# Routed-adapter feed-forward, causal polynomial attention, second routed-adapter feed-forward, with residuals

A Trainium2 kernel in raw Bass, and a series of changes to it. Each change is traced through the code, then its result is given.

The kernel keeps all 64 token tiles in the SBUF buffer `m.x` and runs three parts over it: a feed-forward `ff1` in 16 groups of four tiles, an attention `att` over 32 sequences, and a second feed-forward `ff2`. `run_parts` gives each engine its own software pipeline: unrolled steps, a loop of step pairs, then a list `last` in which the closing steps of one part alternate with the opening steps (negative numbers) of the next. PE writes matmul results into PSUM buffers that the parts share, for example `psH[1]` and `psY`, which serve as `psS` in the attention. ACT makes most high halves of the fp16 splits, exponentials and squares, DVE makes low halves, gates and residual sums, and GPSIMD adds `rstd` and masks. Counting semaphores order the engines: most producers raise a count by one per call, and most consumers wait for a number computed from their group or sequence index.

## The inputs

The reference program's inputs, by name, type and shape:

~~~text
L0_attn_x: float32 [32, 256, 128]
L0_attn_Wq: float32 [128, 256]
L0_attn_Wk: float32 [128, 256]
L0_attn_Wv: float32 [128, 128]
L0_attn_Wo: float32 [128, 128]
L0_ffn_W1: float32 [128, 512]
L0_ffn_b1: float32 [512]
L0_ffn_A1: float32 [3, 128, 8]
L0_ffn_B1: float32 [3, 8, 512]
L0_ffn_R1: float32 [128, 3]
L0_ffn_W2: float32 [512, 128]
L0_ffn_b2: float32 [128]
L0_ffn_A2: float32 [3, 512, 8]
L0_ffn_B2: float32 [3, 8, 128]
L0_ffn_R2: float32 [512, 3]
~~~

## The kernel

This version passes the check below. Parts that the changes do not touch are left out, as marked.

~~~python
from contextlib import ExitStack
import concourse.bass as bass
from concourse import mybir
F32 = mybir.dt.float32
F16 = mybir.dt.float16
ALU = mybir.AluOpType
ACT = mybir.ActivationFunctionType
AX = mybir.AxisListType
P = 128
BATCH, LEN, D = 32, 256, 128
TILES = BATCH * LEN // P
GT = 4
GN = GT * P
GROUPS = TILES // GT
HID = 512
HC = HID // P
E, R = 3, 8
ER = E * R
YW = D + ER + E
ZW = ER + E
SB = 32
SK = 3 * SB
X_PIECES = (0, 2), (2, 4), (4, 8), (8, 16)
OUT_PIECES = (0, 4), (4, 8), (8, 12), (12, 15), (15, 16)
LN_EPS = 1e-5
WS = 4.0
HIDDEN = (slice(0, 2), slice(0, 2)), (slice(0, 1), slice(2, 3)), (slice(1, 2), slice(3, 4))
GATE_LINKS = 6
FF1 = 3, GROUPS, (14, -3, 15, -2, 16, -1)
FF1_PE = 3, GROUPS, (14, -2, 15, 16, -1)
ATT = 3, BATCH, (-3, 30, 31, -2, 32, -1, 33)
ATT_ACT = 3, BATCH, (30, -3, 31, -2, 32, -1, 33)
FF2 = 3, GROUPS, (16,)
ST = LEN // P
NH, FD, HD = 16, 16, 8
SW = LEN + P
ATT_EPS = 1e-12
def split(e, hi, lo, src, scale, hi_made, lo_made):
    e.tensor_scalar(hi, src, scale, None, ALU.mult).then_inc(hi_made, 1)
    e.wait_ge(hi_made, 1)
    e.scalar_tensor_tensor(out=lo, in0=src, scalar=scale, in1=hi, op0=ALU.mult, op1=ALU.subtract).then_inc(lo_made, 1)
def wait_alone(e, semaphore, value, started):
    if not isinstance(value, int):
        value = e.to_reg(value)
    e.wait_ge(started, 1)
    e.wait_ge(semaphore, value)
def exists(g, count):
    return not isinstance(g, int) or 0 <= g < count
def run_parts(e, parts):
    def single(part, g):
        step, before = part[0], part[-1]
        if g in before:
            before[g]()
        step(g, g % 2)
    for g in range(-parts[0][1], 0):
        single(parts[0], g)
    for part, following in zip(parts, [*parts[1:], None]):
        step, lead, count, last, _ = part
        pairs = (count - lead - 2) // 2
        for g in range(2):
            single(part, g)
        with e.Fori(1, 1 + pairs) as pair:
            step(2 * pair, 0)
            step(2 * pair + 1, 1)
        for g in range(2 + 2 * pairs, max(last[:2])):
            single(part, g)
        for g in last:
            single(part if g >= 0 else following, g)
class FeedForward:
    def __init__(self, nc, ctx, name, mem):
        sem = lambda what: ctx.enter_context(nc.semaphore(f"{name}_{what}"))
        self.m = mem
        self.stats = sem("stats")
        self.mean_var = sem("mean_var")
        self.pool_chain = sem("pool_chain")
        self.rstd = sem("rstd")
        self.xn = sem("xn")
        self.xT_ps = sem("xT_ps")
        self.xT_hi = sem("xT_hi")
        self.xT_lo = sem("xT_lo")
        self.z2_ps = sem("z2_ps")
        self.z1_ps = sem("z1_ps")
        self.logits = sem("logits")
        self.exps = sem("exps")
        self.gate_chain = sem("gate_chain")
        self.zs = sem("zs")
        self.zsT_ps = sem("zsT_ps")
        self.zsT2 = sem("zsT2")
        self.zsT1 = sem("zsT1")
        self.h_ps = sem("h_ps")
        self.h_hi = sem("h_hi")
        self.h_lo = sem("h_lo")
        self.y_ps = sem("y_ps")
        self.done = sem("done")
    @staticmethod
    def layers(g):
        return slice(0 if exists(g - 1, GROUPS) else 1, 2 if exists(g + 1, GROUPS) else 1)
    def vector(self, e, x_ready, prepare):
        m = self.m
        def stats(g, p, tiles):
            if tiles[0] == 0:
                x_ready(e, g)
            for t in tiles:
                last = e.bn_stats(m.bn[:, p, t, :], m.x[:, bass.ds(g * GN + t * P, P)])
            if tiles[-1] == GT - 1:
                last.then_inc(self.stats, 1)
# ... lines 107 to 111 left out
        def xT_lo(g, p):
            e.wait_ge(self.xT_hi, g + 1)
            e.tensor_tensor(m.xl[:, p, :], m.psT[:, :], m.xh[:, p, :], ALU.subtract).then_inc(self.xT_lo, 1)
        def gates(g, p):
            of = self.layers(g)
            width = of.stop - of.start
# ... lines 118 to 127 left out
            if exists(g + 3, GROUPS):
                stats(g + 3, 1 - p, (0, 1))
            e.wait_ge(self.exps, g + 2)
            e.tensor_reduce(sm, ex, AX.X, ALU.add).then_inc(self.gate_chain, 1)
            for i in range(of.start, of.stop):
# ... lines 133 to 146 left out
                            ALU.subtract).then_inc(self.zs, 1)
        def h_lo(g, i):
            e.wait_ge(self.h_hi, 3 * g + i + 1)
            ps, cs = HIDDEN[i]
            e.scalar_tensor_tensor(out=m.hl[:, cs, :], in0=m.psH[cs.start // 2][:, ps, :], scalar=0.0,
                                   in1=m.hh[:, cs, :], op0=ALU.max, op1=ALU.subtract).then_inc(self.h_lo, 1)
        def residual(g):
            for half in range(2):
                e.wait_ge(self.y_ps, 2 * g + half + 1)
                xg = m.x[:, bass.ds(g * GN + half * 2 * P, 2 * P)].rearrange("p (t d) -> p t d", d=D)
                e.scalar_tensor_tensor(out=xg, in0=m.psY[:, half, :, 0:D], scalar=0.5 / (WS * WS), in1=xg,
                                       op0=ALU.mult, op1=ALU.add).then_inc(self.done, 1)
        def step(g, p):
            if exists(g - 1, GROUPS) or exists(g + 1, GROUPS):
                gates(g, p)
            elif exists(g + 3, GROUPS):
                stats(g + 3, 1 - p, (0, 1))
            if exists(g, GROUPS):
                h_lo(g, 0)
            if exists(g + 3, GROUPS):
                stats(g + 3, 1 - p, (2, 3))
            if exists(g - 1, GROUPS):
                residual(g - 1)
            if exists(g + 3, GROUPS):
                mean_var(g + 3, 1 - p)
            if exists(g, GROUPS):
                h_lo(g, 1)
                h_lo(g, 2)
            if isinstance(g, int) and g < 0:
                prepare(g)
            if exists(g + 2, GROUPS):
                xT_lo(g + 2, p)
        return step
    def scalar(self, e):
        m = self.m
        def norm(g, p):
            e.wait_ge(self.rstd, g + 1)
            for t in range(GT):
                last = e.activation(m.xn[:, t, :], m.x[:, bass.ds(g * GN + t * P, P)], ACT.Identity,
                                    bias=m.nm[:, p, t:t + 1], scale=m.rs[:, p, t:t + 1])
            last.then_inc(self.xn, 1)
        def xT_hi(g, p):
            e.wait_ge(self.xT_ps, g + 1)
            e.activation(m.xh[:, p, :], m.psT[:, :], ACT.Copy).then_inc(self.xT_hi, 1)
        def exps(g):
            of = self.layers(g)
            e.wait_ge(self.logits, g + 2)
            e.activation(m.ex[:, :, of, :], m.lg[:, :, of, :], ACT.Exp, scale=WS ** -2).then_inc(self.exps, 1)
        def zsT2(g):
            e.wait_ge(self.zsT_ps, g + 3)
            for half in range(2):
                tok = slice(half * GN // 2, (half + 1) * GN // 2)
                e.activation(m.zsT2[:, tok], m.psZT[0:SK, tok], ACT.Copy).then_inc(self.zsT2, 1)
        def zsT1(g, p):
            e.wait_ge(self.zsT_ps, g + 1)
            e.activation(m.zsT1[:, p, :], m.psZT[0:SK, GN:2 * GN], ACT.Copy).then_inc(self.zsT1, 1)
        def h_hi(g, i):
            e.wait_ge(self.h_ps, 3 * g + i + 1)
            ps, cs = HIDDEN[i]
            e.activation(m.hh[:, cs, :], m.psH[cs.start // 2][:, ps, :], ACT.Relu).then_inc(self.h_hi, 1)
        def step(g, p):
            if exists(g - 1, GROUPS) or exists(g + 1, GROUPS):
                exps(g)
            if exists(g, GROUPS):
                h_hi(g, 0)
                h_hi(g, 1)
            if exists(g - 1, GROUPS):
                zsT2(g - 1)
            if exists(g + 1, GROUPS):
                zsT1(g + 1, 1 - p)
            if exists(g, GROUPS):
                h_hi(g, 2)
            if exists(g + 2, GROUPS):
                xT_hi(g + 2, p)
            if exists(g + 3, GROUPS):
                norm(g + 3, 1 - p)
        return step
# ... lines 224 to 233 left out
        def step(g, p):
            if exists(g + 3, GROUPS):
                rstd(g + 3, 1 - p)
        return step
    def tensor(self, e):
        m = self.m
        def mm(out, lhsT, rhs, start, stop):
            return e.matmul(out, lhsT, rhs, start=start, stop=stop, skip_group_check=True)
        def xT(g):
            e.wait_ge(self.xn, g + 1)
            if not (isinstance(g, int) and g == 0):
                e.wait_ge(self.xT_lo, g)
            for t in range(GT):
                last = e.transpose(m.psT[:, t * P:(t + 1) * P], m.xn[:, t, :], m.ident32[:, :])
            last.then_inc(self.xT_ps, 1)
        def z1(g, p, opens):
            if opens and g > 0:
                e.wait_ge(self.zs, g)
            if isinstance(g, int) and g == 0:
                e.wait_ge(m.weights, 1)
            for t in range(GT):
                out, tok = m.psR[:, t, 1, 0:ZW], slice(t * P, (t + 1) * P)
                e.wait_ge(self.xT_hi, g + 1)
                mm(out, m.xh[:, p, tok], m.arh[:, :], opens and t % 2 == 0, False)
                mm(out, m.xh[:, p, tok], m.arl[:, :], False, False)
                e.wait_ge(self.xT_lo, g + 1)
                last = mm(out, m.xl[:, p, tok], m.arh[:, :], False, True)
            last.then_inc(self.z1_ps, 1)
        def zsT(g):
            of = self.layers(g)
            e.wait_ge(self.zs, g + 2)
            for i in range(of.start, of.stop):
                for t in range(GT):
                    last = e.transpose(m.psZT[0:SK, i * GN + t * P:i * GN + (t + 1) * P],
                                       m.zs[:, t, i, :, :].rearrange("p k c -> p (k c)"), m.ident16[:, :])
            last.then_inc(self.zsT_ps, 1)
        def hidden(g, p, i):
            if not (isinstance(g, int) and g == 0):
                e.wait_ge(self.h_lo, 3 * (g - 1) + i + 1)
            if i == 0:
                e.wait_ge(self.zsT1, g + 1)
                if isinstance(g, int) and g == 0:
                    e.wait_ge(m.weights, 3)
            for c in range(HIDDEN[i][1].start, HIDDEN[i][1].stop):
                cols, out = slice(c * P, (c + 1) * P), m.psH[c // 2][:, c % 2, :]
                mm(out, m.w1h[:, cols], m.xh[:, p, :], True, False)
                mm(out, m.w1l[:, cols], m.xh[:, p, :], False, False)
                mm(out, m.w1h[:, cols], m.xl[:, p, :], False, False)
                last = mm(out, m.b1s[:, cols], m.zsT1[:, p, :], False, True)
            last.then_inc(self.h_ps, 1)
        def second(g, i):
            e.wait_ge(self.h_lo, 3 * g + i + 1)
            if isinstance(g, int) and g == 0:
                e.wait_ge(m.weights, 5)
            for half in range(2):
                if i == 0 and not (isinstance(g, int) and g == 0):
                    e.wait_ge(self.done, 2 * g - 1 + half)
                for c in range(HIDDEN[i][1].start, HIDDEN[i][1].stop):
                    for t in (2 * half, 2 * half + 1):
                        out, tok = m.psY[:, half, t % 2, 0:YW], slice(t * P, (t + 1) * P)
                        mm(out, m.hh[:, c, tok], m.w2h[:, c, :], c == 0 and t % 2 == 0, False)
                        mm(out, m.hh[:, c, tok], m.w2l[:, c, :], False, False)
                        last = mm(out, m.hl[:, c, tok], m.w2h[:, c, :], False, c == HC - 1)
            if i == 2:
                last.then_inc(self.z2_ps, 1)
        def adapters2(g):
            for half in range(2):
                e.wait_ge(self.zsT2, 2 * g + half + 1)
                for t in (2 * half, 2 * half + 1):
                    last = mm(m.psY[:, half, t % 2, 0:D], m.zsT2[:, t * P:(t + 1) * P], m.b2s[:, :], False, True)
                last.then_inc(self.y_ps, 1)
        def step(g, p):
            if exists(g, GROUPS):
                hidden(g, p, 0)
                hidden(g, p, 1)
            if exists(g - 1, GROUPS) or exists(g + 1, GROUPS):
                zsT(g)
            if exists(g, GROUPS):
                hidden(g, p, 2)
            if exists(g - 1, GROUPS):
                adapters2(g - 1)
            if exists(g + 2, GROUPS):
                xT(g + 2)
            if exists(g, GROUPS):
                second(g, 0)
                second(g, 1)
                second(g, 2)
            if exists(g + 2, GROUPS):
                z1(g + 2, p, opens=not exists(g, GROUPS))
        return step
class Attention:
    def __init__(self, nc, ctx, name, mem):
        sem = lambda what: ctx.enter_context(nc.semaphore(f"{name}_{what}"))
        self.m = mem
        self.stats = sem("stats")
        self.mean_var = sem("mean_var")
        self.pool_chain = sem("pool_chain")
        self.rstd = sem("rstd")
        self.xn = sem("xn")
        self.xT_ps = sem("xT_ps")
        self.xT_hi = sem("xT_hi")
        self.xT_lo = sem("xT_lo")
        self.qk_ps = sem("qk_ps")
        self.qk_hi = sem("qk_hi")
        self.qk_lo = sem("qk_lo")
        self.hi_again = sem("hi_again")
        self.stack_ps = sem("stack_ps")
        self.stacks = sem("stacks")
        self.v_ps = sem("v_ps")
        self.v_hi = sem("v_hi")
        self.v_lo = sem("v_lo")
        self.s_ps = sem("s_ps")
        self.squares = sem("squares")
        self.masked = sem("masked")
        self.sums_ps = sem("sums_ps")
        self.sums = sem("sums")
        self.ytok_ps = sem("ytok_ps")
        self.y_chain = sem("y_chain")
        self.y = sem("y")
        self.yT_ps = sem("yT_ps")
        self.yT_hi = sem("yT_hi")
        self.yT_lo = sem("yT_lo")
        self.out_ps = sem("out_ps")
        self.done = sem("done")
    def vector(self, e):
        m = self.m
        def tile(b, t):
            return m.x[:, bass.ds(b * LEN + t * P, P)]
        def stats(b):
            for t in range(ST):
                last = e.bn_stats(m.bn[:, 0, t, :], tile(b, t))
            last.then_inc(self.stats, 1)
# ... lines 366 to 378 left out
        def xT_lo(b, p):
            e.wait_ge(self.xT_hi, b + 1)
            e.tensor_tensor(m.axl[:, p, :], m.psT[:, 0:LEN], m.axh[:, p, :], ALU.subtract).then_inc(self.xT_lo, 1)
# ... lines 382 to 385 left out
        def hi_again(b, which):
            e.wait_ge(self.qk_hi, 2 * b + 2)
            e.tensor_copy(m.qk[:, :, which, :, 2 - which, :], m.qk[:, :, which, :, 0, :]).then_inc(self.hi_again, 1)
# ... lines 389 to 392 left out
        def v_lo(b, p):
            e.wait_ge(self.v_hi, b + 1)
            e.tensor_tensor(m.vl[:, p, :, :, 0:HD], m.psV, m.vh[:, p, :, :, 0:HD], ALU.subtract).then_inc(self.v_lo, 1)
        def normalise(b):
            n = b * 2
            e.wait_ge(self.ytok_ps, b + 1)
            e.tensor_scalar(m.den[:, :, :], m.psYt[:, :, :, HD], 2 * WS * ATT_EPS, None, ALU.add).then_inc(self.y_chain, 1)
            e.wait_ge(self.y_chain, n + 1)
            e.reciprocal(m.den[:, :, :], m.den[:, :, :]).then_inc(self.y_chain, 1)
            e.wait_ge(self.y_chain, n + 2)
            e.tensor_tensor(m.yn[:, :, :, :], m.psYt[:, :, :, 0:HD],
                            m.den[:, :, :].unsqueeze(3).broadcast_to([P, ST, NH, HD]), ALU.mult).then_inc(self.y, 1)
        def yT_lo(b):
            e.wait_ge(self.yT_hi, b + 1)
            e.tensor_tensor(m.yl[:, :], m.psT[:, 0:LEN], m.yh[:, :], ALU.subtract).then_inc(self.yT_lo, 1)
        def residual(b):
            e.wait_ge(self.out_ps, b + 1)
            xb = m.x[:, bass.ds(b * LEN, LEN)]
            e.scalar_tensor_tensor(out=xb, in0=m.psT[:, LEN:2 * LEN], scalar=1.0 / WS, in1=xb, op0=ALU.mult,
                                   op1=ALU.add).then_inc(self.done, 1)
        def step(b, p):
            prev, nxt, nxt2, nxt3 = (exists(b + k, BATCH) for k in (-1, 1, 2, 3))
            if exists(b - 2, BATCH):
                residual(b - 2)
            if nxt:
                qk_lo(b + 1, 0)
                qk_lo(b + 1, 1)
                hi_again(b + 1, 0)
                hi_again(b + 1, 1)
            if nxt3:
                stats(b + 3)
            if nxt2:
                xT_lo(b + 2, p)
            if nxt3:
                mean_var(b + 3)
            if prev:
                normalise(b - 1)
            if nxt:
                v_lo(b + 1, 1 - p)
                stack(b + 1, 1 - p, 0, 0)
                stack(b + 1, 1 - p, 0, 1)
            if prev:
                yT_lo(b - 1)
            if nxt:
                stack(b + 1, 1 - p, 1, 0)
            if nxt3:
                norm(b + 3)
            if nxt:
                stack(b + 1, 1 - p, 1, 1)
        return step
    def scalar(self, e):
        m = self.m
        def square(b, k, first):
            e.wait_ge(self.s_ps, 8 * b + k + 1)
            if not first:
                e.wait_ge(self.sums_ps, 4 * (b - 1) + k // 2 + 1)
            e.activation(m.G[:, k, :, :], m.psS[k % 2][:, :, 0:SW], ACT.Square, bias=1.0,
                         scale=0.25 / (WS * WS)).then_inc(self.squares, 1)
        def sums(b, half):
            e.wait_ge(self.sums_ps, 4 * b + 2 * half + 2)
            e.activation(m.YT[:, half, :], m.psU[:, half, :], ACT.Copy).then_inc(self.sums, 1)
        def xT_hi(b, p):
            e.wait_ge(self.xT_ps, b + 1)
            e.activation(m.axh[:, p, :], m.psT[:, 0:LEN], ACT.Copy).then_inc(self.xT_hi, 1)
        def v_hi(b, p):
            e.wait_ge(self.v_ps, b + 1)
            for t in range(ST):
                e.activation(m.vf[:, p, t, :, :, 0:HD], m.psV[:, t, :, :].rearrange("p (u r) c -> p u r c", r=2),
                             ACT.Copy)
            e.activation(m.vh[:, p, :, :, 0:HD], m.psV, ACT.Copy).then_inc(self.v_hi, 1)
        def qk_hi(b, t):
            e.wait_ge(self.qk_ps, 2 * b + t + 1)
            e.activation(m.qk[:, t, :, :, 0, :], m.psQK[:, t, :, :, :], ACT.Copy).then_inc(self.qk_hi, 1)
        def yT_hi(b):
            e.wait_ge(self.yT_ps, b + 1)
            e.activation(m.yh[:, :], m.psT[:, 0:LEN], ACT.Copy).then_inc(self.yT_hi, 1)
        def step(b, p):
            prev, main, nxt, nxt2 = (exists(b + k, BATCH) for k in (-1, 0, 1, 2))
            zero = isinstance(b, int) and b == 0
            if nxt:
                qk_hi(b + 1, 0)
                qk_hi(b + 1, 1)
            if main:
                square(b, 0, zero)
                square(b, 1, zero)
            if prev:
                sums(b - 1, 1)
            if nxt2:
                xT_hi(b + 2, p)
            if main:
                square(b, 2, zero)
                square(b, 3, zero)
            if nxt:
                v_hi(b + 1, 1 - p)
            if main:
                square(b, 4, zero)
                square(b, 5, zero)
                sums(b, 0)
            if prev:
                yT_hi(b - 1)
            if main:
                square(b, 6, zero)
                square(b, 7, zero)
        return step
# ... lines 497 to 510 left out
        def step(b, p):
            main = exists(b, BATCH)
            if main:
                for k in range(4):
                    mask(b, k)
            if exists(b + 3, BATCH):
                rstd(b + 3)
            if main:
                for k in range(4, NH // 2):
                    mask(b, k)
        return step
    def tensor(self, e):
        m = self.m
        def mm(out, lhsT, rhs, start, stop, **kw):
            return e.matmul(out, lhsT, rhs, start=start, stop=stop, skip_group_check=True, **kw)
        def xT(b, free):
            e.wait_ge(self.xn, b + 1)
            if free:
                e.wait_ge(self.done, b - 3)
            for t in range(ST):
                last = e.transpose(m.psT[:, t * P:(t + 1) * P], m.xn[:, t, :], m.ident32[:, :])
            last.then_inc(self.xT_ps, 1)
        def v(b, p, tokens, free):
            e.wait_ge(self.xT_lo, b + 2 if tokens else b + 1)
            if free:
                e.wait_ge(self.done, b - 2)
            for t in range(ST):
                out, tok = m.psT[:, LEN + t * P:LEN + (t + 1) * P], slice(t * P, (t + 1) * P)
# ... lines 539 to 542 left out
        def project(b, p, t, stacks):
            e.wait_ge(self.xT_lo, b + 1)
            if stacks:
                e.wait_ge(self.stacks, 4 * (b - 1) + t + 3)
            out, tok = m.psH[0][:, t, :], slice(t * P, (t + 1) * P)
            mm(out, m.axh[:, p, tok], m.wqkh[:, :], True, False)
            mm(out, m.axh[:, p, tok], m.wqkl[:, :], False, False)
            mm(out, m.axl[:, p, tok], m.wqkh[:, :], False, True).then_inc(self.qk_ps, 1)
        def stack(b, which, half):
            if which == 0:
# ... lines 553 to 560 left out
            last.then_inc(self.stack_ps, 1)
        def scores(b, p, k, first):
            if k >= 2 or not first:
                e.wait_ge(self.squares, 8 * b + k - 1)
            if k % 4 == 0:
                e.wait_ge(self.stacks, 4 * b + 3 + k // 4)
            for h in range(2):
                rows = slice(64 * h, 64 * h + 64)
                for kt, (n0, c0) in enumerate(((0, 0), (P, LEN))):
                    last = mm(m.psS[k % 2][:, h, c0:c0 + LEN - n0], m.stack[1][rows, p, k, kt * P:(kt + 1) * P],
                              m.stack[0][rows, p, k, n0:LEN], kt == 0, kt == 1, tile_position=(64 * h, 0))
            last.then_inc(self.s_ps, 1)
        def head_sums(b, p, j, free):
# ... lines 574 to 580 left out
            out = m.psU[:, j // 2, :]
            for kt, n0, c0 in ((0, 0, 0), (1, P, LEN)):
                for i in range(4):
                    v = m.vf[:, p, kt, 4 * (j // 2) + i, :, :].rearrange("p r c -> p (r c)")
                    last = mm(out[32 * i:32 * i + 32, n0:LEN], v[:, 32 * (j % 2):32 * (j % 2) + 32],
                              m.G[:, 2 * j + i // 2, i % 2, c0:c0 + LEN - n0], kt == 0 and j % 2 == 0,
                              kt == 1 and j % 2 == 1, tile_position=(0, 32 * i))
            last.then_inc(self.sums_ps, 1)
        def ytok(b, p, projected, stacked):
            e.wait_ge(self.sums, 2 * b + 2)
            if projected:
                e.wait_ge(self.qk_lo, 2 * b + 6)
            elif stacked:
                e.wait_ge(self.stacks, 4 * b + 8)
            for t in range(ST):
                for j in range(2):
                    mm(m.psYf[:, t, j, :], m.YT[:, j, t * P:(t + 1) * P], m.ident32[:, :], j == 0, False,
                       is_transpose=True)
                for kt in range(t + 1):
                    upto = m.ones_tri[:, (t - kt) * P:(t - kt + 1) * P]
                    for vv in (m.vh, m.vl):
                        last = mm(m.psYt[:, t, :, 0:HD + 1], upto, vv[:, p, kt, :, :], False, kt == t)
            last.then_inc(self.ytok_ps, 1)
        def yT(b, v_there):
            e.wait_ge(self.y, b + 1)
            if v_there:
                e.wait_ge(self.v_lo, b + 3)
            else:
                e.wait_ge(self.done, b)
            for t in range(ST):
                last = e.transpose(m.psT[:, t * P:(t + 1) * P], m.yn[:, t, :, :].rearrange("p h c -> p (h c)"),
                                   m.ident32[:, :])
            last.then_inc(self.yT_ps, 1)
        def output(b):
            e.wait_ge(self.yT_lo, b + 1)
            for t in range(ST):
                out, tok = m.psT[:, LEN + t * P:LEN + (t + 1) * P], slice(t * P, (t + 1) * P)
                mm(out, m.yh[:, tok], m.woh[:, :], t == 0, False)
                mm(out, m.yh[:, tok], m.wol[:, :], False, False)
                last = mm(out, m.yl[:, tok], m.woh[:, :], False, True)
            last.then_inc(self.out_ps, 1)
        def begin():
            project(0, 0, 0, False)
            project(0, 0, 1, False)
            xT(1, False)
        def step(b, p):
            prev, main, nxt, nxt2 = (exists(b + k, BATCH) for k in (-1, 0, 1, 2))
            zero, begun = (isinstance(b, int) and b == k for k in (0, -1))
            if nxt and not begun:
                project(b + 1, 1 - p, 0, main)
                project(b + 1, 1 - p, 1, main)
            if exists(b - 2, BATCH):
                output(b - 2)
            if main:
                scores(b, p, 0, zero)
                scores(b, p, 1, zero)
            if prev:
                head_sums(b - 1, 1 - p, 3, True)
            if main:
                scores(b, p, 2, zero)
            if nxt2 and not begun:
                xT(b + 2, not (isinstance(b, int) and b < 2))
            if main:
                scores(b, p, 3, zero)
            if prev:
                ytok(b - 1, 1 - p, nxt, main)
            if main:
                head_sums(b, p, 0, not zero)
            if nxt:
                v(b + 1, 1 - p, nxt2, not (isinstance(b, int) and b < 2))
            if main:
                scores(b, p, 4, zero)
            if nxt:
                if prev:
                    e.wait_ge(self.y, b)
                stack(b + 1, 0, 0)
                stack(b + 1, 0, 1)
            if main:
                scores(b, p, 5, zero)
                head_sums(b, p, 1, not zero)
            if prev:
                yT(b - 1, nxt)
            if nxt:
                stack(b + 1, 1, 0)
                stack(b + 1, 1, 1)
            if main:
                scores(b, p, 6, zero)
                scores(b, p, 7, zero)
                head_sums(b, p, 2, not zero)
# ... lines 670 to 672 left out
def program(nc, x, Wq, Wk, Wv, Wo, W1, b1, A1, B1, R1, W2, b2, A2, B2, R2, out):
    with ExitStack() as ctx:
        m = Memory()
        def sb(name, shape, dt):
            return ctx.enter_context(nc.sbuf_tensor(name, shape, dt))
        def ps(name, shape, dt=F32):
            return ctx.enter_context(nc.psum_tensor(name, shape, dt))
        def sem(name):
            return ctx.enter_context(nc.semaphore(name))
# ... lines 682 to 728 left out
        m.den = sb("den", [P, ST, NH], F32)
        m.yn = sb("yn", [P, ST, NH, HD], F32)
        m.yh, m.yl = sb("yh", [P, LEN], F16), sb("yl", [P, LEN], F16)
        m.psH = [ps(f"psH{i}", [P, 2, GN]) for i in two]
# ... lines 733 to 740 left out
        m.psYf = m.psH[0][:, :, 0:2 * P].rearrange("p t (j c) -> p t j c", c=P)
        m.psYt = m.psH[0][:, :, 0:2 * P].rearrange("p t (h c) -> p t h c", c=16)
        m.psS = [m.psH[1][:, :, :], m.psY[:, :, :, :].rearrange("p a b n -> p a (b n)")]
        m.psV = m.psT[:, LEN:2 * LEN].rearrange("p (t h c) -> p t h c", h=NH, c=HD)
        m.psU = bank[:, :].rearrange("p (j n) -> p j n", n=LEN)
        x_in = [sem(f"x_in{i}") for i in range(len(X_PIECES))]
        routing_in, first_in, second_in, att_in = (sem(f"{n}_in") for n in ("routing", "first", "second", "att"))
        consts = sem("consts")
        ident16 = sem("ident16_made")
        pads = sem("pads")
        m.started = sem("started")
        hi_made = [sem(f"hi_made{i}") for i in range(3)]
        stack_chain = [sem(f"stack_chain{i}") for i in range(2)]
        m.weights = sem("weights")
        att_prep = sem("att_prep")
        stored = sem("stored")
        ff1 = FeedForward(nc, ctx, "ff1", m)
        att = Attention(nc, ctx, "att", m)
        ff2 = FeedForward(nc, ctx, "ff2", m)
        block = ctx.enter_context(nc.Block())
        @block.sync
        def _(sp):
            xt = x.rearrange("b l d -> (b l) d").rearrange("(t p) d -> p t d", p=P)
            xs = m.x[:, :].rearrange("p (t d) -> p t d", d=D)
            def load_x(i):
                tiles = slice(GT * X_PIECES[i][0], GT * X_PIECES[i][1])
                sp.dma_start(xs[:, tiles, :], xt[:, tiles, :]).then_inc(x_in[i], 16)
            load_x(0)
            sp.dma_start(ar_in[:, 0:ER].rearrange("p (e r) -> p e r", r=R), A1.rearrange("e d r -> d e r")).then_inc(routing_in, 16)
            sp.dma_start(ar_in[:, ER:ZW], R1).then_inc(routing_in, 16)
            sp.dma_start(w1_in[:, :], W1).then_inc(first_in, 16)
            sp.wait_ge(consts, 3)
            for k in range(3):
                sp.dma_start(b1_in[k * SB:k * SB + ER, :], B1.rearrange("e r h -> (e r) h")).then_inc(first_in, 16)
                sp.dma_start(b1_in[k * SB + ER:k * SB + ER + 1, :], b1.rearrange("(a n) -> a n", a=1)).then_inc(first_in, 16)
            load_x(1)
            sp.dma_start(w2_in[:, :, 0:D], W2.rearrange("(c p) d -> p c d", p=P)).then_inc(second_in, 16)
            for c in range(HC):
                rows = slice(c * P, (c + 1) * P)
                sp.dma_start(w2_in[:, c, D:D + ER].rearrange("p (e r) -> p e r", r=R),
                             A2[:, rows, :].rearrange("e d r -> d e r")).then_inc(second_in, 16)
            sp.dma_start(w2_in[:, :, D + ER:YW], R2.rearrange("(c p) e -> p c e", p=P)).then_inc(second_in, 16)
            for k in range(3):
                sp.dma_start(b2_in[k * SB:k * SB + ER, :], B2.rearrange("e r h -> (e r) h")).then_inc(second_in, 16)
                sp.dma_start(b2_in[k * SB + ER:k * SB + ER + 1, :], b2.rearrange("(a n) -> a n", a=1)).then_inc(second_in, 16)
            for i in range(2, len(X_PIECES)):
                load_x(i)
            for w, c0 in ((Wq, 0), (Wk, NH * FD)):
                for j in range(NH // 8):
                    cols = slice(j * 8 * FD, (j + 1) * 8 * FD)
                    for r in range(2):
                        sp.dma_start(aw_in[:, c0 + cols.start:c0 + cols.stop].rearrange(
                            "p (r i c) -> p r i c", r=2, c=FD)[:, r, :, :],
                            w[:, cols].rearrange("p (i r c) -> p i r c", r=2, c=FD)[:, :, r, :]).then_inc(att_in, 16)
            for w, c0 in ((Wv, 2 * NH * FD), (Wo, 2 * NH * FD + D)):
                sp.dma_start(aw_in[:, c0:c0 + w.shape[1]], w).then_inc(att_in, 16)
            ot = out.rearrange("b l d -> (b l) d").rearrange("(t p) d -> p t d", p=P)
            for g0, g1 in OUT_PIECES:
                tiles = slice(GT * g0, GT * g1)
                sp.wait_ge(ff2.done, 2 * g1)
                sp.dma_start(ot[:, tiles, :], xs[:, tiles, :]).then_inc(stored, 16)
            sp.wait_ge(stored, 16 * len(OUT_PIECES))
        ROUTING_DMAS, FIRST_DMAS, SECOND_DMAS, ATT_DMAS = 2, 1 + 6, 2 + HC + 6, 2 * NH // 4 + 2
        @block.gpsimd
        def _(pool):
            pool.memset(b1_in[:, :], 0.0).then_inc(consts, 1)
            pool.memset(b2_in[:, :], 0.0).then_inc(consts, 1)
            pool.memset(m.neg_half[:, :], -0.5).then_inc(consts, 1)
            pool.memset(m.ident32[:, :], 0.0).then_inc(consts, 1)
            pool.memset(row_scale[:, 0:1], 1.0 / (R * WS)).then_inc(consts, 1)
            pool.memset(row_scale[:, 1:2], 1.0 / R).then_inc(consts, 1)
            pool.wait_ge(consts, 6)
            pool.affine_select(out=m.ident32[:, :], in_=m.ident32[:, :], compare_op=ALU.not_equal, fill=1.0, base=0,
                               pattern=[[-1, P]], channel_multiplier=1).then_inc(consts, 1)
            n = 7
            for k in range(3):
                for layer in range(2):
                    pool.wait_ge(consts, n)
                    pool.affine_select(out=row_scale[:, layer:layer + 1], in_=row_scale[:, layer:layer + 1],
                                       compare_op=ALU.not_equal, fill=WS ** (layer + 1), base=-(k * SB + ER),
                                       pattern=[[0, 1]], channel_multiplier=1).then_inc(consts, 1)
                    n += 1
            def attention_masks():
                pool.memset(m.ones_tri[:, :], 1.0).then_inc(att_prep, 1)
                for which in two:
                    pool.memset(m.qk[:, :, which, :, 3, :], 0.0).then_inc(att_prep, 1)
                pool.wait_ge(att_prep, 3)
                pool.affine_select(out=m.ones_tri[:, :], in_=m.ones_tri[:, :], compare_op=ALU.is_ge, fill=0.0, base=0,
                                   pattern=[[1, LEN]], channel_multiplier=-1).then_inc(att_prep, 1)
            def attention_pads():
                pool.memset(m.vf[:, :, :, :, :, :], 0.0).then_inc(att_prep, 1)
                pool.wait_ge(att_prep, 5)
                for t in range(ST):
                    pool.memset(m.vf[:, :, t, :, :, HD:HD + 1], WS).then_inc(att_prep, 1)
                pool.memset(m.vh[:, :, :, :, HD:HD + 1], WS).then_inc(att_prep, 1)
                pool.memset(m.vl[:, :, :, :, HD:HD + 1], 0.0).then_inc(att_prep, 1)
            def attention_weights_hi():
                pool.wait_ge(att_in, 16 * ATT_DMAS)
                pool.tensor_scalar(aw_sc[:, :], aw_in[:, :], WS, None, ALU.mult).then_inc(att_prep, 1)
                pool.tensor_scalar(m.awh[:, :], aw_in[:, :], WS, None, ALU.mult).then_inc(att_prep, 1)
            def attention_weights_lo():
                pool.wait_ge(att_prep, 11)
                pool.tensor_tensor(m.awl[:, :], aw_sc[:, :], m.awh[:, :], ALU.subtract).then_inc(att_prep, 1)
            run_parts(pool, [(ff1.gpsimd(pool), *FF1, {0: attention_masks, 1: attention_pads, 12: attention_weights_hi,
                                                       13: attention_weights_lo}),
                             (att.gpsimd(pool), *ATT, {}),
                             (ff2.gpsimd(pool), *FF2, {})])
        CONSTS, ATT_PREP = 13, 12
        @block.vector
        def _(dve):
            dve.memset(m.zs[:, :, :, :, :], 0.0).then_inc(pads, 1)
            dve.wait_ge(pads, 1)
            dve.memset(m.ve[:, :], 0.0).then_inc(m.started, 1)
            for i in two:
                dve.memset(m.zs[:, :, i, 0:3:2, ER:ER + 1], 1.0).then_inc(pads, 1)
            dve.wait_ge(pads, 3)
            def stack_weights(src, sc, st, layer, chain):
                dve.tensor_scalar(sc[:, :], src[:, :], row_scale[:, layer:layer + 1], None, ALU.mult).then_inc(chain, 1)
                dve.wait_ge(chain, 1)
                dve.tensor_copy(st[:, :], sc[:, :]).then_inc(chain, 1)
                dve.wait_ge(chain, 2)
                lo = slice(2 * SB, SK)
                dve.tensor_tensor(st[lo, :], sc[lo, :], st[lo, :], ALU.subtract).then_inc(m.weights, 1)
            def prepare(g):
                if g == -3:
                    dve.wait_ge(routing_in, 16 * ROUTING_DMAS)
                    split(dve, m.arh[:, :], m.arl[:, :], ar_in[:, :], WS * WS, hi_made[0], m.weights)
                if g == -2:
                    dve.wait_ge(first_in, 16 * FIRST_DMAS)
                    dve.wait_ge(consts, CONSTS)
                    split(dve, m.w1h[:, :], m.w1l[:, :], w1_in[:, :], WS, hi_made[1], m.weights)
                    stack_weights(b1_in, b1_sc, m.b1s, 0, stack_chain[0])
                if g == -1:
                    dve.wait_ge(second_in, 16 * SECOND_DMAS)
                    split(dve, m.w2h[:, :, :], m.w2l[:, :, :], w2_in[:, :, :], WS, hi_made[2], m.weights)
                    stack_weights(b2_in, b2_sc, m.b2s, 1, stack_chain[1])
            def x_ready(e, g):
                for i, (g0, g1) in enumerate(X_PIECES):
                    if not isinstance(g, int) or g0 <= g < g1:
                        e.wait_ge(x_in[i], 16)
            def sequences_ready(e, g):
                e.wait_ge(att.done, 2 * g + 2 if isinstance(g, int) else BATCH)
            run_parts(dve, [
                (ff1.vector(dve, x_ready, prepare), *FF1, {}),
                (att.vector(dve), *ATT, {
                    -3: lambda: dve.wait_ge(ff1.done, 2 * 2),
                    -1: lambda: dve.wait_ge(att_prep, ATT_PREP),
                    0: lambda: dve.wait_ge(ff1.done, 2 * GROUPS)}),
                (ff2.vector(dve, sequences_ready, lambda g: None), *FF2, {})])
        @block.scalar
        def _(act):
            act.wait_ge(consts, 7)
            act.activation(m.ident16[:, :], m.ident32[:, :], ACT.Copy).then_inc(ident16, 1)
            run_parts(act, [
                (ff1.scalar(act), *FF1, {}),
                (att.scalar(act), *ATT_ACT, {-1: lambda: act.wait_ge(att_prep, ATT_PREP)}),
                (ff2.scalar(act), *FF2, {})])
        @block.tensor
        def _(pe):
            pe.wait_ge(consts, 7)
            pe.wait_ge(ident16, 1)
            att_step, begin_attention = att.tensor(pe)
            def begin():
                pe.wait_ge(att_prep, ATT_PREP)
                begin_attention()
            def first_tokens():
                pe.wait_ge(att.yT_lo, BATCH - 1)
                pe.wait_ge(att.squares, 8 * BATCH)
            run_parts(pe, [
                (ff1.tensor(pe), *FF1_PE, {GROUPS: begin}),
                (att_step, *ATT, {0: lambda: pe.wait_ge(ff1.done, 2 * GROUPS)}),
                (ff2.tensor(pe), *FF2, {-2: first_tokens,
                                        -1: lambda: pe.wait_ge(att.yT_lo, BATCH),
                                        0: lambda: pe.wait_ge(att.done, BATCH)})])
_INS = ["L0_attn_x", "L0_attn_Wq", "L0_attn_Wk", "L0_attn_Wv", "L0_attn_Wo", "L0_ffn_W1", "L0_ffn_b1", "L0_ffn_A1",
        "L0_ffn_B1", "L0_ffn_R1", "L0_ffn_W2", "L0_ffn_b2", "L0_ffn_A2", "L0_ffn_B2", "L0_ffn_R2"]
def kernel(**inputs):
    import numpy as np
    from concourse import bacc
    from concourse.bass_utils import run_bass_kernel_spmd
    nc = bacc.Bacc("TRN2", target_bir_lowering=False, num_devices=1)
    arrays, args = {}, []
    for name in _INS:
        a = np.ascontiguousarray(inputs[name])
        arrays[f"in_{name}"] = a
        args.append(nc.dram_tensor(f"in_{name}", a.shape, mybir.dt.from_np(a.dtype), kind="ExternalInput").ap())
    args.append(nc.dram_tensor("out_x", (BATCH, LEN, D), F32, kind="ExternalOutput").ap())
# ... lines 928 to 930 left out
~~~

## The check

Each version is built for the chip and then run in the instruction-level simulator with its race detector on. The run must end, and the outputs must be finite and agree with the reference within bounds. A version can fail by a data race (a PSUM bank conflict among them), a semaphore race, a deadlock, NaN or inf, wrong values, a read of memory that it has not written, or a refusal by the build. The simulator fills memory that was never written with NaN and refuses most reads of bytes that still belong to an earlier tile.

## Change 1, to the kernel above

~~~diff
--- before.py
+++ after.py
@@ -20,7 +20,7 @@
 ZW = ER + E
 SB = 32
 SK = 3 * SB
-X_PIECES = (0, 2), (2, 4), (4, 8), (8, 16)
+X_PIECES = (0, 1), (1, 2), (2, 4), (4, 8), (8, 16)
 OUT_PIECES = (0, 4), (4, 8), (8, 12), (12, 15), (15, 16)
 LN_EPS = 1e-5
 WS = 4.0
@@ -67,9 +67,10 @@
         for g in last:
             single(part if g >= 0 else following, g)
 class FeedForward:
-    def __init__(self, nc, ctx, name, mem):
+    def __init__(self, nc, ctx, name, mem, gates_apart):
         sem = lambda what: ctx.enter_context(nc.semaphore(f"{name}_{what}"))
         self.m = mem
+        self.gates_apart = gates_apart
         self.stats = sem("stats")
         self.mean_var = sem("mean_var")
         self.pool_chain = sem("pool_chain")
@@ -156,8 +157,11 @@
                 xg = m.x[:, bass.ds(g * GN + half * 2 * P, 2 * P)].rearrange("p (t d) -> p t d", d=D)
                 e.scalar_tensor_tensor(out=xg, in0=m.psY[:, half, :, 0:D], scalar=0.5 / (WS * WS), in1=xg,
                                        op0=ALU.mult, op1=ALU.add).then_inc(self.done, 1)
+        self.first_gates = lambda: gates(-1, 1)
         def step(g, p):
-            if exists(g - 1, GROUPS) or exists(g + 1, GROUPS):
+            if isinstance(g, int) and g == -1 and self.gates_apart:
+                pass
+            elif exists(g - 1, GROUPS) or exists(g + 1, GROUPS):
                 gates(g, p)
             elif exists(g + 3, GROUPS):
                 stats(g + 3, 1 - p, (0, 1))
@@ -204,8 +208,11 @@
             e.wait_ge(self.h_ps, 3 * g + i + 1)
             ps, cs = HIDDEN[i]
             e.activation(m.hh[:, cs, :], m.psH[cs.start // 2][:, ps, :], ACT.Relu).then_inc(self.h_hi, 1)
+        self.first_exps = lambda: exps(-1)
         def step(g, p):
-            if exists(g - 1, GROUPS) or exists(g + 1, GROUPS):
+            if isinstance(g, int) and g == -1 and self.gates_apart:
+                pass
+            elif exists(g - 1, GROUPS) or exists(g + 1, GROUPS):
                 exps(g)
             if exists(g, GROUPS):
                 h_hi(g, 0)
@@ -754,9 +761,9 @@
         m.weights = sem("weights")
         att_prep = sem("att_prep")
         stored = sem("stored")
-        ff1 = FeedForward(nc, ctx, "ff1", m)
+        ff1 = FeedForward(nc, ctx, "ff1", m, gates_apart=False)
         att = Attention(nc, ctx, "att", m)
-        ff2 = FeedForward(nc, ctx, "ff2", m)
+        ff2 = FeedForward(nc, ctx, "ff2", m, gates_apart=True)
         block = ctx.enter_context(nc.Block())
         @block.sync
         def _(sp):
@@ -768,12 +775,13 @@
             load_x(0)
             sp.dma_start(ar_in[:, 0:ER].rearrange("p (e r) -> p e r", r=R), A1.rearrange("e d r -> d e r")).then_inc(routing_in, 16)
             sp.dma_start(ar_in[:, ER:ZW], R1).then_inc(routing_in, 16)
+            load_x(1)
             sp.dma_start(w1_in[:, :], W1).then_inc(first_in, 16)
             sp.wait_ge(consts, 3)
             for k in range(3):
                 sp.dma_start(b1_in[k * SB:k * SB + ER, :], B1.rearrange("e r h -> (e r) h")).then_inc(first_in, 16)
                 sp.dma_start(b1_in[k * SB + ER:k * SB + ER + 1, :], b1.rearrange("(a n) -> a n", a=1)).then_inc(first_in, 16)
-            load_x(1)
+            load_x(2)
             sp.dma_start(w2_in[:, :, 0:D], W2.rearrange("(c p) d -> p c d", p=P)).then_inc(second_in, 16)
             for c in range(HC):
                 rows = slice(c * P, (c + 1) * P)
@@ -783,7 +791,7 @@
             for k in range(3):
                 sp.dma_start(b2_in[k * SB:k * SB + ER, :], B2.rearrange("e r h -> (e r) h")).then_inc(second_in, 16)
                 sp.dma_start(b2_in[k * SB + ER:k * SB + ER + 1, :], b2.rearrange("(a n) -> a n", a=1)).then_inc(second_in, 16)
-            for i in range(2, len(X_PIECES)):
+            for i in range(3, len(X_PIECES)):
                 load_x(i)
             for w, c0 in ((Wq, 0), (Wk, NH * FD)):
                 for j in range(NH // 8):
@@ -885,7 +893,8 @@
                 (att.vector(dve), *ATT, {
                     -3: lambda: dve.wait_ge(ff1.done, 2 * 2),
                     -1: lambda: dve.wait_ge(att_prep, ATT_PREP),
-                    0: lambda: dve.wait_ge(ff1.done, 2 * GROUPS)}),
+                    0: lambda: dve.wait_ge(ff1.done, 2 * GROUPS),
+                    BATCH: lambda: ff2.first_gates()}),
                 (ff2.vector(dve, sequences_ready, lambda g: None), *FF2, {})])
         @block.scalar
         def _(act):
@@ -893,7 +902,9 @@
             act.activation(m.ident16[:, :], m.ident32[:, :], ACT.Copy).then_inc(ident16, 1)
             run_parts(act, [
                 (ff1.scalar(act), *FF1, {}),
-                (att.scalar(act), *ATT_ACT, {-1: lambda: act.wait_ge(att_prep, ATT_PREP)}),
+                (att.scalar(act), *ATT_ACT, {
+                    -1: lambda: act.wait_ge(att_prep, ATT_PREP),
+                    BATCH: lambda: ff2.first_exps()}),
                 (ff2.scalar(act), *FF2, {})])
         @block.tensor
         def _(pe):
~~~

The first piece of `x` is loaded as two DMAs, and the second feed-forward's `gates(-1, 1)` and `exps(-1)` run just before the attention's step `BATCH` instead of in step -1. Two things are to be checked: whether every semaphore that `first_gates` and `first_exps` wait on is reached by work queued ahead on each engine, and whether each `x_in` semaphore covers the groups `x_ready` assigns to it.

`first_gates` calls `gates(-1, 1)` and `first_exps` calls `exps(-1)`, with `p` = `-1 % 2` = 1, and the new test removes both calls from step -1. Each moves across one step of its queue, 32. On DVE that step holds `residual(30)`, `normalise(31)` and `yT_lo(31)`, on ACT `sums(31, 1)` and `yT_hi(31)`; all raise attention counts only. PE's entry -2 stands ahead of 32, so `z1(0, ...)` is queued; its gate `first_tokens` asks `att.yT_lo` 31 and `att.squares` 256, both supplied by steps up to 31. Its `xT_hi` and `xT_lo` counts of 1 come from step -2 on ACT and DVE. `stats(2, 0, (0, 1))` asks `att.done` 6, and steps up to 31 give 30. `gates(-1, 1)` also awaits `exps` 1, which `first_exps` raises ahead of step 32 on ACT. Nothing awaited lies in the step passed over.

`x_in` has one semaphore for each of five pieces. `load_x(0)`, `load_x(1)`, `load_x(2)` and `range(3, 5)` issue each once, with 16. `x_ready` sends group 0 to `x_in[0]`, group 1 to `x_in[1]`, groups 2 and 3 to `x_in[2]`; with a loop register it waits for all five.

Verdict: it passes the check.

Result: the version passed the check.

## Change 2, on top of change 1

~~~diff
--- before.py
+++ after.py
@@ -20,7 +20,7 @@
 ZW = ER + E
 SB = 32
 SK = 3 * SB
-X_PIECES = (0, 1), (1, 2), (2, 4), (4, 8), (8, 16)
+X_PIECES = (0, 2), (2, 4), (4, 8), (8, 16)
 OUT_PIECES = (0, 4), (4, 8), (8, 12), (12, 15), (15, 16)
 LN_EPS = 1e-5
 WS = 4.0
@@ -277,7 +277,7 @@
         def hidden(g, p, i):
             if not (isinstance(g, int) and g == 0):
                 e.wait_ge(self.h_lo, 3 * (g - 1) + i + 1)
-            if i == 0:
+            if i == 0 or isinstance(g, int) and g == 0:
                 e.wait_ge(self.zsT1, g + 1)
                 if isinstance(g, int) and g == 0:
                     e.wait_ge(m.weights, 3)
@@ -312,7 +312,8 @@
         def step(g, p):
             if exists(g, GROUPS):
                 hidden(g, p, 0)
-                hidden(g, p, 1)
+                if not (isinstance(g, int) and g == 0):
+                    hidden(g, p, 1)
             if exists(g - 1, GROUPS) or exists(g + 1, GROUPS):
                 zsT(g)
             if exists(g, GROUPS):
@@ -321,6 +322,8 @@
                 adapters2(g - 1)
             if exists(g + 2, GROUPS):
                 xT(g + 2)
+            if isinstance(g, int) and g == -1:
+                hidden(0, 0, 1)
             if exists(g, GROUPS):
                 second(g, 0)
                 second(g, 1)
@@ -775,13 +778,12 @@
             load_x(0)
             sp.dma_start(ar_in[:, 0:ER].rearrange("p (e r) -> p e r", r=R), A1.rearrange("e d r -> d e r")).then_inc(routing_in, 16)
             sp.dma_start(ar_in[:, ER:ZW], R1).then_inc(routing_in, 16)
-            load_x(1)
             sp.dma_start(w1_in[:, :], W1).then_inc(first_in, 16)
             sp.wait_ge(consts, 3)
             for k in range(3):
                 sp.dma_start(b1_in[k * SB:k * SB + ER, :], B1.rearrange("e r h -> (e r) h")).then_inc(first_in, 16)
                 sp.dma_start(b1_in[k * SB + ER:k * SB + ER + 1, :], b1.rearrange("(a n) -> a n", a=1)).then_inc(first_in, 16)
-            load_x(2)
+            load_x(1)
             sp.dma_start(w2_in[:, :, 0:D], W2.rearrange("(c p) d -> p c d", p=P)).then_inc(second_in, 16)
             for c in range(HC):
                 rows = slice(c * P, (c + 1) * P)
@@ -791,7 +793,7 @@
             for k in range(3):
                 sp.dma_start(b2_in[k * SB:k * SB + ER, :], B2.rearrange("e r h -> (e r) h")).then_inc(second_in, 16)
                 sp.dma_start(b2_in[k * SB + ER:k * SB + ER + 1, :], b2.rearrange("(a n) -> a n", a=1)).then_inc(second_in, 16)
-            for i in range(3, len(X_PIECES)):
+            for i in range(2, len(X_PIECES)):
                 load_x(i)
             for w, c0 in ((Wq, 0), (Wk, NH * FD)):
                 for j in range(NH // 8):
~~~

`X_PIECES` returns to four pieces, and group 0's `hidden(0, 0, 1)` moves from step 0 into step -1 with its own waits on `zsT1` and `weights`. Two things are to be checked: whether the count of `h_ps` that each `h_hi(0, i)` awaits implies the `psH` columns it reads are written, and whether `psH[1]` is free of the attention's scores when the second feed-forward writes it early.

`hidden` raises `h_ps` once per call, and `h_hi(0, i)` waits `3 * g + i + 1`, that is 1, 2 and 3. PE's calls for group 0 now come as i = 1 in step -1, then i = 0 and i = 2 in step 0. Count 1 stands for chunk 2 in `psH[1]`, count 2 for chunks 0 and 1 in `psH[0]`, count 3 for chunk 3. `h_hi(0, 1)` and `h_hi(0, 2)` are still covered. `h_hi(0, 0)` is not: it passes at count 1, which step -1 has already given, and reads all of `psH[0]`. `hidden(0, 0, 0)` writes `psH[0]` with eight matmuls in step 0, and only the last of them raises `h_ps`, to 2.

In the second feed-forward, PE's step -1 comes after step -2, whose `first_tokens` waits `att.squares` 256 = 8 * 32. Every `square` has then read `psS[0]`, which is `psH[1]`, so the early write finds it free.

The break is in the first feed-forward: ACT's Relu reads the banks of `psH[0]` while PE is still writing chunks 0 and 1, with no count between them.

Verdict: it fails with a data race.

Result: the version failed with a data race.

~~~text
PsumBankConflict: PSUM bank conflict (core 0): Activation READ(psH0) and the earlier PE WRITE(psH0) both use PSUM bank 0, partitions 0-31, and nothing orders them: the earlier instruction is PE instruction #44 and engine Activation is only synchronized with PE instructions through #40. Two engines may not access one 2048-byte PSUM bank within the same 32-partition quadrant at the same time, reads included and whether or not their bytes overlap (here partitions 0-127 on PE and 0-127 on Activation): the bank is one single-ported RAM per partition and the hardware does not arbitrate. On trn2 the NEFF runs to completion and NRT reports TRAINIUM_NC_ERROR_TYPE_PSUM_COLLISION (NRT_EXEC_COMPLETED_WITH_ERR, code 1004), a colliding read can return corrupted data and a colliding Activation or DVE write is mostly dropped; measured for every pairing of a PE write, an Activation read or write and a DVE read or write in one block, clean across quadrants and across banks. Order the two with a semaphore wait, or put them on different banks. (neuron-cc's scheduler fences such pairs, in a pass concourse does not run; Tile serializes the accesses to each PSUM bank.)
[cut]
~~~

## Change 3, on top of change 1

This one passes the check and is taken as given; a later change starts from it.

~~~diff
--- before.py
+++ after.py
@@ -26,11 +26,11 @@
 WS = 4.0
 HIDDEN = (slice(0, 2), slice(0, 2)), (slice(0, 1), slice(2, 3)), (slice(1, 2), slice(3, 4))
 GATE_LINKS = 6
-FF1 = 3, GROUPS, (14, -3, 15, -2, 16, -1)
-FF1_PE = 3, GROUPS, (14, -2, 15, 16, -1)
-ATT = 3, BATCH, (-3, 30, 31, -2, 32, -1, 33)
-ATT_ACT = 3, BATCH, (30, -3, 31, -2, 32, -1, 33)
-FF2 = 3, GROUPS, (16,)
+FF1 = 3, GROUPS, (GROUPS - 2, -3, GROUPS - 1, -2, GROUPS, -1)
+FF1_PE = 3, GROUPS, (GROUPS - 2, -2, GROUPS - 1, GROUPS, -1)
+ATT = 3, BATCH, (-3, BATCH - 2, BATCH - 1, -2, BATCH, -1, BATCH + 1)
+ATT_ACT = 3, BATCH, (BATCH - 2, -3, BATCH - 1, -2, BATCH, -1, BATCH + 1)
+FF2 = 3, GROUPS, (GROUPS,)
 ST = LEN // P
 NH, FD, HD = 16, 16, 8
 SW = LEN + P
@@ -633,12 +633,15 @@
         def step(b, p):
             prev, main, nxt, nxt2 = (exists(b + k, BATCH) for k in (-1, 0, 1, 2))
             zero, begun = (isinstance(b, int) and b == k for k in (0, -1))
+            if zero:
+                scores(b, p, 0, zero)
+                scores(b, p, 1, zero)
             if nxt and not begun:
                 project(b + 1, 1 - p, 0, main)
                 project(b + 1, 1 - p, 1, main)
             if exists(b - 2, BATCH):
                 output(b - 2)
-            if main:
+            if main and not zero:
                 scores(b, p, 0, zero)
                 scores(b, p, 1, zero)
             if prev:
~~~

## Change 4, on top of change 3

~~~diff
--- before.py
+++ after.py
@@ -606,7 +606,7 @@
                 for kt in range(t + 1):
                     upto = m.ones_tri[:, (t - kt) * P:(t - kt + 1) * P]
                     for vv in (m.vh, m.vl):
-                        last = mm(m.psYt[:, t, :, 0:HD + 1], upto, vv[:, p, kt, :, :], False, kt == t)
+                        last = mm(m.psYt[:, t, :, 0:HD + 1], upto, vv[:, p, kt, :, 0:HD + 1], False, kt == t)
             last.then_inc(self.ytok_ps, 1)
         def yT(b, v_there):
             e.wait_ge(self.y, b + 1)
@@ -633,15 +633,12 @@
         def step(b, p):
             prev, main, nxt, nxt2 = (exists(b + k, BATCH) for k in (-1, 0, 1, 2))
             zero, begun = (isinstance(b, int) and b == k for k in (0, -1))
-            if zero:
-                scores(b, p, 0, zero)
-                scores(b, p, 1, zero)
             if nxt and not begun:
                 project(b + 1, 1 - p, 0, main)
                 project(b + 1, 1 - p, 1, main)
             if exists(b - 2, BATCH):
                 output(b - 2)
-            if main and not zero:
+            if main:
                 scores(b, p, 0, zero)
                 scores(b, p, 1, zero)
             if prev:
~~~

The moving operand of the value matmuls in `ytok` is sliced to `0:HD + 1`, and the first two `scores` calls of step 0 return to their place after `project`. Two things are to be checked: whether the sliced `vh` and `vl` still match the columns of `psYt` that are written, and whether `project(1, ...)` can complete its `xT_lo` and `stacks` waits with no `scores` issued before it.

`psYt[:, t, :, 0:HD + 1]` addresses 16 heads of 9 columns, 144 in all, and `vv[:, p, kt, :, 0:HD + 1]` supplies 16 times 9, also 144. Columns 0 to 7 are written by `v_hi` for `vh` and by `v_lo` for `vl`. Column 8 is set by `attention_pads` to `WS` and 0.0, and PE awaited `att_prep` 12 in `begin`. Operand and output match column for column, including column `HD`, which `normalise` reads as the denominator.

`project(1, 1 - p, t, main)` waits `xT_lo` 2 and `stacks` 3, then 4. `xT_lo(1, ...)` is in DVE's step -1 and needs `xT_hi` 2 from ACT's step -1, which needs `xT_ps` 2 from `xT(1, False)` in `begin`. The four `stack` calls for sequence 0 stand in step -1 on PE and on DVE. All of this is queued before step 0, and the first `square`, which consumes scores, comes only in ACT's step 0 behind `qk_hi(1, 1)`. The following `scores(0, p, 0, zero)` asks `stacks` 3, already passed at 4, and `ff1.done` 32 has freed `psS`.

Verdict: it passes the check.

Result: the version passed the check.

## Change 5, on top of change 1

~~~diff
--- before.py
+++ after.py
@@ -321,6 +321,8 @@
                 adapters2(g - 1)
             if exists(g + 2, GROUPS):
                 xT(g + 2)
+            if isinstance(g, int) and g == -1:
+                hidden(0, 0, 1)
             if exists(g, GROUPS):
                 second(g, 0)
                 second(g, 1)
@@ -633,12 +635,15 @@
         def step(b, p):
             prev, main, nxt, nxt2 = (exists(b + k, BATCH) for k in (-1, 0, 1, 2))
             zero, begun = (isinstance(b, int) and b == k for k in (0, -1))
+            if zero:
+                scores(b, p, 0, zero)
+                scores(b, p, 1, zero)
             if nxt and not begun:
                 project(b + 1, 1 - p, 0, main)
                 project(b + 1, 1 - p, 1, main)
             if exists(b - 2, BATCH):
                 output(b - 2)
-            if main:
+            if main and not zero:
                 scores(b, p, 0, zero)
                 scores(b, p, 1, zero)
             if prev:
~~~

A call `hidden(0, 0, 1)` is added to step -1 of the feed-forward's tensor engine, and the attention's first two `scores` calls of step 0 move ahead of `project`. Two things are to be checked: whether `h_ps` counts still match the `psH` chunks that `h_hi` reads, and whether the moved `scores` calls find their `stacks` ready and `psS` free.

`hidden(0, 0, 1)` now runs twice, so `h_ps` becomes 1 for the added chunk 2, 2 for `hidden(0, 0, 0)`, then 3 and 4. `h_hi(0, 0)` waits 1 and would read `psH[0]` before `hidden(0, 0, 0)` has ended, which is a fault in ACT's step 0.

The moved `scores` calls hold: the first waits `stacks` 3, the count that `project(1, 1 - p, 0, main)` asks too, and `ff1.done` 32 together with `h_lo` 48 have freed `psY` and `psH[1]`.

An earlier fault lies in what the added call reads. `hidden` waits for `zsT1` and `weights` only under `if i == 0:`, and here i is 1. Its fourth matmul reads `m.zsT1[:, 0, :]` in PE's step -1, after `zsT(-1)` and `xT(1)`. ACT fills that buffer in its own step -1 by `zsT1(0, 0)`, which waits only `zsT_ps` 1, raised by `zsT(-1)`. PE never waits for the count `zsT1` before the read, and ACT knows nothing of PE past `zsT(-1)`, so the write and the read are unordered. Step -1 precedes `h_hi(0, 0)` in ACT's queue, so this race is met first.

Verdict: it fails with a data race.

Result: the version failed with a data race.

~~~text
RaceCondition: Single-core race (core 0)
WRITE(zsT1) without proper synchronization with prior op READ(zsT1) which is PE instruction #28, but this WRITE is only synchronized with PE instructions through #20.
Prior Instruction I-3085 :  PE Matmult out=[dt.float32@psH1_set:[[1024, 128], [1, 512]]] in=[dt.float16@zsT1_set:[[1024, 96], [1, 512]], dt.float16@b1s_set+256:[[512, 96], [1, 128]]] start_tensor_calc=False stop_tensor_calc=True tile_size=(128, 128) tile_position=(0, 0)  update:S[ff1_h_ps]++1
Current Instruction I-2158 : ACT Activation wait:S[ff1_zsT_ps]>=1 out=[dt.float16@zsT1_set:[[1024, 96], [1, 512]]] in=[dt.float16@psB_set+512:[[1024, 96], [1, 512]], 0, 1, 0] func=ActivationFunctionType.Copy  update:S[ff1_zsT1]++1
~~~

## Change 6, on top of change 1

~~~diff
--- before.py
+++ after.py
@@ -20,7 +20,7 @@
 ZW = ER + E
 SB = 32
 SK = 3 * SB
-X_PIECES = (0, 1), (1, 2), (2, 4), (4, 8), (8, 16)
+X_PIECES = (0, 2), (2, 4), (4, 8), (8, 16)
 OUT_PIECES = (0, 4), (4, 8), (8, 12), (12, 15), (15, 16)
 LN_EPS = 1e-5
 WS = 4.0
@@ -775,13 +775,12 @@
             load_x(0)
             sp.dma_start(ar_in[:, 0:ER].rearrange("p (e r) -> p e r", r=R), A1.rearrange("e d r -> d e r")).then_inc(routing_in, 16)
             sp.dma_start(ar_in[:, ER:ZW], R1).then_inc(routing_in, 16)
-            load_x(1)
             sp.dma_start(w1_in[:, :], W1).then_inc(first_in, 16)
             sp.wait_ge(consts, 3)
             for k in range(3):
                 sp.dma_start(b1_in[k * SB:k * SB + ER, :], B1.rearrange("e r h -> (e r) h")).then_inc(first_in, 16)
                 sp.dma_start(b1_in[k * SB + ER:k * SB + ER + 1, :], b1.rearrange("(a n) -> a n", a=1)).then_inc(first_in, 16)
-            load_x(2)
+            load_x(1)
             sp.dma_start(w2_in[:, :, 0:D], W2.rearrange("(c p) d -> p c d", p=P)).then_inc(second_in, 16)
             for c in range(HC):
                 rows = slice(c * P, (c + 1) * P)
@@ -791,7 +790,7 @@
             for k in range(3):
                 sp.dma_start(b2_in[k * SB:k * SB + ER, :], B2.rearrange("e r h -> (e r) h")).then_inc(second_in, 16)
                 sp.dma_start(b2_in[k * SB + ER:k * SB + ER + 1, :], b2.rearrange("(a n) -> a n", a=1)).then_inc(second_in, 16)
-            for i in range(3, len(X_PIECES)):
+            for i in range(2, len(X_PIECES)):
                 load_x(i)
             for w, c0 in ((Wq, 0), (Wk, NH * FD)):
                 for j in range(NH // 8):
~~~

The first two pieces of `x` are merged into one DMA again, and the later `load_x` calls are renumbered and placed accordingly. Two things are to be checked: whether the `load_x` calls issue every entry of `X_PIECES` exactly once, and whether `x_ready` waits on the `x_in` semaphore of the piece that holds each group, in the unrolled steps and in the loop alike.

`X_PIECES` has four entries, and `x_in` gets `range(len(X_PIECES))` = 4 semaphores. SP calls `load_x(0)` for groups 0 and 1, `load_x(1)` after the `b1` rows for groups 2 and 3, then `range(2, 4)` for groups 4 to 7 and 8 to 15. Every piece is issued once, one DMA of 16 on its own semaphore, so a value of 16 means the whole piece has landed. The one wait on SP ahead of `load_x(1)` is `consts` 3, which the first three GPSIMD memsets supply without any input of `x`.

`stats` calls `x_ready` when `tiles[0] == 0`, before the first `bn_stats` of a group. With an integer, `g0 <= g < g1` holds for exactly one piece: groups 0 and 1 wait on `x_in[0]`, 2 and 3 on `x_in[1]`, group 4 on `x_in[2]`. In the loop, steps 2 to 11 call it for groups 5 to 14 with a register, `not isinstance(g, int)` is true, and all four semaphores are awaited. Step 12 handles group 15 by `x_in[3]`. No tile is read before its piece is in.

Verdict: it passes the check.

Result: the version passed the check.
